# A change to a kernel

A Trainium2 kernel in Tile for eight cores. Each change is traced through the code before it is run; then its result is given, and at the end why.

## The reference

~~~python
import numpy as np
import jax
import jax.numpy as jnp
def _softmax(x, axis=-1):
    return jax.nn.softmax(x, axis=axis)
def _gelu(x):
    return jax.nn.gelu(x, approximate=True)
def _silu(x):
    return jax.nn.silu(x)
def _sigmoid(x):
    return jax.nn.sigmoid(x)
def _layernorm(x, axis=-1, eps=1e-5):
    m = jnp.mean(x, axis=axis, keepdims=True)
    v = jnp.var(x, axis=axis, keepdims=True)
    return (x - m) / jnp.sqrt(v + eps)
def _scatter_add(tgt, idx, src, axis=0):
    return tgt.at[idx].add(src)
def _segment_sum(src, seg, n):
    return jax.ops.segment_sum(src, seg, n)
kernel_name = 'mk_conv_preact_d1_conv_nchw256_20b66c'
def setup_float32(seed: int = 0):
    np.random.seed(seed)
    _w = jnp.asarray
    def _rec_inputs():
        import jax
        import jax.numpy as jnp
        _gk = jax.random.key(0)
        x = -2.928e-05 + 0.1 * jax.random.normal(jax.random.fold_in(_gk, 1), (4, 256, 64, 64), jnp.float32)
        return x
    x = _rec_inputs()
    def _L0_conv_setup():
        import jax, jax.numpy as jnp
        import numpy as np
        B, C, H, W = (4, 256, 64, 64)
        CI = C // 2
        EPS = 1e-05
        key = jax.random.key(0)
        ks = jax.random.split(key, 3)
        return {'x': jax.random.normal(ks[0], (B, C, H, W), dtype=jnp.float32) * 0.1, 'g_w': jax.random.normal(ks[1], (CI, C), dtype=jnp.float32) * 0.05, 'g_b': jnp.zeros((CI,), dtype=jnp.float32), 'W_w': jax.random.normal(ks[2], (C, CI), dtype=jnp.float32) * 0.05, 'W_b': jnp.zeros((C,), dtype=jnp.float32), 'gamma': jnp.ones((C,), dtype=jnp.float32), 'beta': jnp.zeros((C,), dtype=jnp.float32)}
    _L0_conv_all = _L0_conv_setup()
    _L0_conv_in = {k: v for k, v in _L0_conv_all.items() if k in ('g_w', 'g_b', 'W_w', 'W_b', 'gamma', 'beta', )}
    del _L0_conv_all
    return {
        "x": x,
        "L0_conv_g_w": _L0_conv_in["g_w"],
        "L0_conv_g_b": _L0_conv_in["g_b"],
        "L0_conv_W_w": _L0_conv_in["W_w"],
        "L0_conv_W_b": _L0_conv_in["W_b"],
        "L0_conv_gamma": _L0_conv_in["gamma"],
        "L0_conv_beta": _L0_conv_in["beta"],
    }
def reference_float32(x, L0_conv_g_w, L0_conv_g_b, L0_conv_W_w, L0_conv_W_b, L0_conv_gamma, L0_conv_beta):
    import jax
    import jax.numpy as jnp
    def _L0_conv_ref(x, g_w, g_b, W_w, W_b, gamma, beta):
        import jax, jax.numpy as jnp
        import numpy as np
        B, C, H, W = (4, 256, 64, 64)
        CI = C // 2
        EPS = 1e-05
        b, c, h, w = x.shape
        n = h * w
        ci = g_w.shape[0]
        g_x = jnp.einsum('oc,bchw->bohw', g_w, x) + g_b[None, :, None, None]
        g_x = g_x.reshape(b, ci, n).transpose(0, 2, 1)
        theta = x.reshape(b, c, n).transpose(0, 2, 1)
        phi = x.reshape(b, c, n)
        f = jnp.einsum('bnc,bcm->bnm', theta, phi)
        attn = jax.nn.softmax(f, axis=-1)
        y = jnp.einsum('bnm,bmc->bnc', attn, g_x)
        y = y.transpose(0, 2, 1).reshape(b, ci, h, w)
        wy = jnp.einsum('oc,bchw->bohw', W_w, y) + W_b[None, :, None, None]
        mean = wy.mean(axis=(0, 2, 3))
        var = wy.var(axis=(0, 2, 3))
        wy = (wy - mean[None, :, None, None]) * jax.lax.rsqrt(var[None, :, None, None] + EPS)
        wy = wy * gamma[None, :, None, None] + beta[None, :, None, None]
        return wy + x
    def _gn(v, G=32, eps=1e-5):
        B_, C_, H_, W_ = v.shape
        g = v.reshape(B_, G, C_ // G, H_, W_)
        m = jnp.mean(g, axis=(2, 3, 4), keepdims=True)
        s = jnp.var(g, axis=(2, 3, 4), keepdims=True)
        return ((g - m) / jnp.sqrt(s + eps)).reshape(v.shape)
    def _ln_c(v, eps=1e-6):
        m = jnp.mean(v, axis=1, keepdims=True)
        s = jnp.var(v, axis=1, keepdims=True)
        return (v - m) / jnp.sqrt(s + eps)
    def _ln_t(v, eps=1e-5):
        m = jnp.mean(v, axis=-1, keepdims=True)
        s = jnp.var(v, axis=-1, keepdims=True)
        return (v - m) / jnp.sqrt(s + eps)
    def _to_tokens(v):
        B_, C_, H_, W_ = v.shape
        return v.reshape(B_, C_, H_ * W_).transpose(0, 2, 1)
    def _from_tokens(t, like):
        B_, C_, H_, W_ = like.shape
        return t.transpose(0, 2, 1).reshape(B_, C_, H_, W_)
    x = x + _L0_conv_ref(_gn(x), L0_conv_g_w, L0_conv_g_b, L0_conv_W_w, L0_conv_W_b, L0_conv_gamma, L0_conv_beta)
    return x
_drawn_inputs = setup_float32
def setup_float32(seed=0):
    import zlib
    import numpy as np
    out = dict(_drawn_inputs(seed))
    spreads = {'L0_conv_g_b': (0.0, 0.1),
     'L0_conv_W_b': (0.0, 0.1),
     'L0_conv_gamma': (1.0, 0.2),
     'L0_conv_beta': (0.0, 0.1)}
    factors = {}
    for name, (base, spread) in spreads.items():
        noise = np.random.default_rng([zlib.crc32(name.encode()), seed]).standard_normal(out[name].shape)
        drawn = base * np.exp(spread * noise) if base else spread * noise
        out[name] = jnp.asarray(drawn.astype(out[name].dtype))
    for name, factor in factors.items():
        out[name] = (out[name] * factor).astype(out[name].dtype)
    return out
def setup_inputs():
    return {k: jnp.asarray(v).astype(jnp.bfloat16) for k, v in setup_float32(0).items()}
def reference(**inputs):
    out = reference_float32(**{k: v.astype(jnp.float32) for k, v in inputs.items()})
    return jax.tree.map(lambda v: v.astype(jnp.bfloat16), out)
~~~

## The kernel

This version passes the check below.

~~~python
import numpy as np
import concourse.bass as bass
from concourse import mybir
F32 = mybir.dt.float32
BF = mybir.dt.bfloat16
AF = mybir.ActivationFunctionType
ALU = mybir.AluOpType
AX = mybir.AxisListType
PS = bass.MemoryType.PSUM
NP = 4096
NQ = 2048
def input_shard_spec():
    return {}
def kernel(tc, ins, outs):
    nc = tc.nc
    x, out = ins["x"], outs[0]
    xv = x.rearrange("b (h p) y w -> p b h (y w)", p=128)
    ov = out.rearrange("b (h p) y w -> p b h (y w)", p=128)
    consts = np.zeros((128, 256), np.float32)
    consts[:, :128] = np.eye(128)
    consts[:, 128:] = (np.arange(128)[:, None] // 8 == np.arange(128)[None, :] // 8) / 8.0
    cten = nc.inline_tensor(consts, name="consts")
    with tc.tile_pool(name="keep", bufs=1) as kp, tc.tile_pool(name="wk", bufs=3) as wk, \
            tc.tile_pool(name="sm", bufs=4) as sm, \
            tc.tile_pool(name="pf", bufs=2, space=PS) as pf, \
            tc.tile_pool(name="pa", bufs=2, space=PS) as pa, \
            tc.tile_pool(name="pm", bufs=1, space=PS) as pm:
        pid = nc.sync.partition_id()
        batch = pid // 2
        half = pid % 2
        xs = kp.tile([128, 2, NP], BF, name="xs")
        for s in range(4):
            off = ((half + s // 2) % 2) * 2048 + (s % 2) * 1024
            nc.sync.dma_start(out=xs[:, :, s * 1024:(s + 1) * 1024],
                              in_=xv[:, bass.ds(batch, 1), :, bass.ds(off, 1024)])
        cs = kp.tile([128, 256], F32, name="cs")
        nc.scalar.dma_start(out=cs[:], in_=cten[:])
        gwr = kp.tile([128, 256], BF, name="gwr")
        nc.scalar.dma_start(out=gwr[:], in_=ins["L0_conv_g_w"][:, :])
        wwr = kp.tile([128, 2, 128], BF, name="wwr")
        nc.scalar.dma_start(out=wwr[:], in_=ins["L0_conv_W_w"].rearrange("(h p) c -> p h c", p=128))
        gb2 = kp.tile([128, 2, 2], BF, name="gb2")
        nc.scalar.dma_start(out=gb2[:, 0, :], in_=ins["L0_conv_gamma"].rearrange("(h p) -> p h", p=128))
        nc.scalar.dma_start(out=gb2[:, 1, :], in_=ins["L0_conv_beta"].rearrange("(h p) -> p h", p=128))
        idb = kp.tile([128, 128], BF, name="idb")
        nc.vector.tensor_copy(idb[:], cs[:, :128])
        ones = kp.tile([128, 1], F32, name="ones")
        nc.vector.memset(ones[:], 1.0)
        mh = kp.tile([128, 2], F32, name="mh")
        nc.vector.memset(mh[:], -0.5)
        st = kp.tile([128, 2, 8, 6], F32, name="st")
        for k in range(8):
            for h in range(2):
                nc.vector.bn_stats(st[:, h, k, :], xs[:, h, k * 512:(k + 1) * 512])
        mv = kp.tile([128, 2, 2], F32, name="mv")
        for h in range(2):
            nc.vector.bn_aggr(mv[:, h, :], st[:, h].rearrange("p k s -> p (k s)"))
            nc.vector.scalar_tensor_tensor(mv[:, h, 1:2], mv[:, h, 0:1], mv[:, h, 0:1], mv[:, h, 1:2], op0=ALU.mult, op1=ALU.add)
        pg = pm.tile([128, 512], F32, name="misc", tag="misc")
        nc.tensor.matmul(pg[:, :4], cs[:, 128:256], mv[:].rearrange("p h s -> p (h s)"), start=True, stop=True)
        gm = kp.tile([128, 2, 2], F32, name="gm")
        nc.vector.tensor_copy(gm[:].rearrange("p h s -> p (h s)"), pg[:, :4])
        ab = kp.tile([128, 2, 2], F32, name="ab")
        va = kp.tile([128, 2], F32, name="va")
        nc.vector.tensor_tensor(va[:], gm[:, :, 0], gm[:, :, 0], ALU.mult)
        nc.vector.tensor_tensor(va[:], gm[:, :, 1], va[:], ALU.subtract)
        nc.vector.tensor_scalar(va[:], va[:], 1e-5, None, op0=ALU.add)
        nc.gpsimd.tensor_tensor(ab[:, 0, :], va[:], mh[:], ALU.pow)
        nc.vector.scalar_tensor_tensor(ab[:, 1, :], gm[:, :, 0], -1.0, ab[:, 0, :], op0=ALU.mult, op1=ALU.mult)
        u = kp.tile([128, 2, NP], BF, name="u")
        for k in range(4):
            for h in range(2):
                sl = slice(k * 1024, (k + 1) * 1024)
                nc.vector.tensor_scalar(u[:, h, sl], xs[:, h, sl], ab[:, 0, h:h + 1], ab[:, 1, h:h + 1], op0=ALU.mult, op1=ALU.add)
        gwT = kp.tile([128, 2, 128], BF, name="gwT")
        WT = kp.tile([128, 2, 128], BF, name="WT")
        WTf = kp.tile([128, 2, 128], F32, name="WTf")
        for h in range(2):
            pt = pm.tile([128, 512], F32, name="misc", tag="misc")
            ptb = pt[:].bitcast(BF)
            nc.tensor.transpose(ptb[:, :128], gwr[:, h * 128:(h + 1) * 128], idb[:])
            nc.tensor.transpose(ptb[:, 128:256], wwr[:, h, :], idb[:])
            nc.vector.tensor_copy(gwT[:, h, :], ptb[:, :128])
            nc.vector.tensor_copy(WT[:, h, :], ptb[:, 128:256])
            nc.vector.tensor_copy(WTf[:, h, :], ptb[:, 128:256])
        gk = kp.tile([128, 32, 132], BF, name="gk")
        nc.vector.memset(gk[:, :, 128:129], 1.0)
        for kk in range(8):
            pt = pm.tile([128, 512], F32, name="misc", tag="misc")
            for j in range(4):
                k = kk * 4 + j
                for h in range(2):
                    nc.tensor.matmul(pt[:, j * 128:(j + 1) * 128], u[:, h, k * 128:(k + 1) * 128], gwT[:, h, :], start=(h == 0), stop=(h == 1))
            nc.scalar.copy(gk[:, kk * 4:kk * 4 + 4, :128], pt[:].rearrange("p (j c) -> p j c", j=4))
        yT = kp.tile([128, NQ], BF, name="yT")
        pG = pm.tile([128, 512], F32, name="pG")
        for t in range(16):
            qs = slice(t * 128, (t + 1) * 128)
            acc = [pa.tile([128, 512], F32, name="acc", tag="acc") for _ in range(2)]
            nm = sm.tile([128, 4], F32, name="nm")
            for c in range(4):
                f = pf.tile([128, 1024], F32, name="f", tag="f")
                for n in range(2):
                    for h in range(2):
                        cs_ = c * 1024 + n * 512
                        nc.tensor.matmul(f[:, n * 512:(n + 1) * 512], u[:, h, qs], u[:, h, cs_:cs_ + 512], start=(h == 0), stop=(h == 1))
                nc.vector.tensor_reduce(nm[:, c:c + 1], f[:], axis=AX.X, op=ALU.max, negate=True)
                e = wk.tile([128, 1024], BF, name="e")
                nc.scalar.activation(e[:], f[:], AF.Exp, bias=nm[:, c:c + 1])
                et = wk.tile([128, 8, 128], BF, name="et")
                nc.sync.dma_start_transpose(out=et[:], in_=e[:])
                for j in range(8):
                    nc.tensor.matmul(acc[c // 2][:, (c % 2) * 256:(c % 2) * 256 + 129], et[:, j, :], gk[:, c * 8 + j, :129], start=(j == 0), stop=(j == 7))
            nmx = sm.tile([128, 1], F32, name="nmx")
            nc.vector.tensor_reduce(nmx[:], nm[:], axis=AX.X, op=ALU.min)
            ek = sm.tile([128, 4], F32, name="ek")
            nc.scalar.activation(ek[:], nm[:], AF.Exp, bias=nmx[:], scale=-1.0)
            yn = wk.tile([128, 132], F32, name="yn")
            nc.vector.tensor_scalar(yn[:, :129], acc[0][:, :129], ek[:, 0:1], None, op0=ALU.mult)
            for c in range(1, 4):
                nc.vector.scalar_tensor_tensor(yn[:, :129], acc[c // 2][:, (c % 2) * 256:(c % 2) * 256 + 129], ek[:, c:c + 1], yn[:, :129], op0=ALU.mult, op1=ALU.add)
            rd = sm.tile([128, 1], F32, name="rd")
            nc.vector.reciprocal(rd[:], yn[:, 128:129])
            y = wk.tile([128, 132], BF, name="y")
            nc.vector.tensor_scalar(y[:, :128], yn[:, :128], rd[:], None, op0=ALU.mult)
            nc.vector.memset(y[:, 128:129], 1.0)
            nc.tensor.matmul(pG[:, :129], y[:, :128], y[:, :129], start=(t == 0), stop=(t == 15))
            pt = pm.tile([128, 512], F32, name="misc", tag="misc")
            ptb = pt[:].bitcast(BF)
            nc.tensor.transpose(ptb[:, :128], y[:, :128], idb[:])
            nc.vector.tensor_copy(yT[:, qs], ptb[:, :128])
        gmsg = kp.tile([128, 136], F32, name="gmsg")
        nc.vector.memset(gmsg[:], 0.0)
        nc.vector.tensor_copy(gmsg[:, :129], pG[:, :129])
        nc.vector.tensor_copy(gmsg[:, 129:133], ab[:].rearrange("p s h -> p (s h)"))
        gall = kp.tile([128, 8, 136], F32, name="gall")
        yall = kp.tile([128, 8, NQ], BF, name="yall")
        with tc.collective(replica_groups=[list(range(8))], shared_outs=[gall[:], yall[:]], sems=2) as cc:
            r0, r1 = cc.sems
            cc.remote_dma_broadcast_einops(gall[:], gmsg[:], remote_sem=r0, repeat="R p f -> S p R f")
            cc.remote_dma_broadcast_einops(yall[:], yT[:], remote_sem=r1, repeat="R p f -> S p R f")
            cc.wait_inc(r0, 16, acquire=[gall[:]])
            cc.wait_inc(r1, 16, acquire=[yall[:]])
        Gs = kp.tile([128, 129], F32, name="Gs")
        nc.vector.tensor_reduce(Gs[:], gall[:, :, :129].rearrange("p r f -> p f r"), axis=AX.X, op=ALU.add)
        nc.vector.tensor_scalar(Gs[:], Gs[:], 1.0 / (4 * NP), None, op0=ALU.mult)
        pt = pm.tile([128, 512], F32, name="misc", tag="misc")
        nc.tensor.matmul(pt[:, :256], Gs[:, :128], WTf[:].rearrange("p h o -> p (h o)"), start=True, stop=True)
        pr = kp.tile([128, 256], F32, name="pr")
        nc.vector.tensor_tensor(pr[:], pt[:, :256], WTf[:].rearrange("p h o -> p (h o)"), ALU.mult)
        pt = pm.tile([128, 512], F32, name="misc", tag="misc")
        for h in range(2):
            nc.tensor.matmul(pt[:, h:h + 1], pr[:, h * 128:(h + 1) * 128], ones[:], start=True, stop=True)
            nc.tensor.matmul(pt[:, 2 + h:3 + h], WTf[:, h, :], Gs[:, 128:129], start=True, stop=True)
        em = kp.tile([128, 4], F32, name="em")
        nc.vector.tensor_copy(em[:], pt[:, :4])
        vr = kp.tile([128, 2], F32, name="vr")
        nc.vector.tensor_tensor(vr[:], em[:, 2:4], em[:, 2:4], ALU.mult)
        nc.vector.tensor_tensor(vr[:], em[:, 0:2], vr[:], ALU.subtract)
        sc = kp.tile([128, 2], F32, name="sc")
        nc.vector.tensor_scalar(vr[:], vr[:], 1e-5, None, op0=ALU.add)
        nc.gpsimd.tensor_tensor(sc[:], vr[:], mh[:], ALU.pow)
        nc.vector.tensor_tensor(sc[:], sc[:], gb2[:, 0, :], ALU.mult)
        tb = kp.tile([128, 2], F32, name="tb")
        nc.vector.tensor_tensor(tb[:], sc[:], em[:, 2:4], ALU.mult)
        nc.vector.tensor_tensor(tb[:], gb2[:, 1, :], tb[:], ALU.subtract)
        for b in range(4):
            for h in range(2):
                A = sm.tile([128, 2], F32, name="A")
                nc.vector.tensor_scalar(A[:, 0:1], gall[:, 2 * b, 129 + h:130 + h], 1.0, None, op0=ALU.add)
                nc.vector.tensor_tensor(A[:, 1:2], gall[:, 2 * b, 131 + h:132 + h], tb[:, h:h + 1], ALU.add)
                for q in range(4):
                    xr = wk.tile([128, 1024], BF, name="xr")
                    nc.sync.dma_start(out=xr[:], in_=xv[:, b, h, q * 1024:(q + 1) * 1024])
                    nc.vector.tensor_scalar(xr[:], xr[:], A[:, 0:1], A[:, 1:2], op0=ALU.mult, op1=ALU.add)
                    f = pf.tile([128, 1024], F32, name="f", tag="f")
                    for n in range(2):
                        nc.tensor.matmul(f[:, n * 512:(n + 1) * 512], WT[:, h, :], yall[:, 2 * b + q // 2, (q % 2) * 1024 + n * 512:(q % 2) * 1024 + n * 512 + 512], start=True, stop=True)
                    o = wk.tile([128, 1024], BF, name="o")
                    nc.vector.scalar_tensor_tensor(o[:], f[:], sc[:, h:h + 1], xr[:], op0=ALU.mult, op1=ALU.add)
                    nc.scalar.dma_start(out=ov[:, b, h, q * 1024:(q + 1) * 1024], in_=o[:])
~~~

## The check

Each version is built for the chip and then run in the instruction-level simulator with its race detector on. The run must end, and the outputs must be finite and agree with the reference within bounds. A version can fail by a data race, a semaphore race, a deadlock, NaN or inf, wrong values, a read of memory that it has not written, or a refusal by the build. The simulator fills memory that was never written with NaN and refuses most reads of bytes that still belong to an earlier tile. Tile gives a tile its slot at its first write; tiles of one tag take their slots in the order in which the code first writes them, while other ready work may be reordered; a deadlock over slots is found when the kernel is built.

## Change 1, to the kernel above

~~~diff
--- before.py
+++ after.py
@@ -1,14 +1,18 @@
 import numpy as np
 import concourse.bass as bass
 from concourse import mybir
+from concourse.libnrt import get_dma_mask_from_physical, logical_to_physical_core_id, PhysicalAddress
 F32 = mybir.dt.float32
 BF = mybir.dt.bfloat16
 AF = mybir.ActivationFunctionType
 ALU = mybir.AluOpType
 AX = mybir.AxisListType
 PS = bass.MemoryType.PSUM
+POOL = mybir.EngineType.Pool
 NP = 4096
-NQ = 2048
+NTOT = 4 * NP
+S_SH, T_SH, N_MID = 46.0, -34.0, 256.0
+DIRECT = {0: [0, 1, 4, 5], 1: [1, 4, 5], 2: [2, 3, 6, 7], 3: [3, 6, 7], 4: [6, 7], 5: [6, 7], 6: [], 7: []}
 def input_shard_spec():
     return {}
 def kernel(tc, ins, outs):
@@ -16,24 +20,32 @@
     x, out = ins["x"], outs[0]
     xv = x.rearrange("b (h p) y w -> p b h (y w)", p=128)
     ov = out.rearrange("b (h p) y w -> p b h (y w)", p=128)
-    consts = np.zeros((128, 256), np.float32)
-    consts[:, :128] = np.eye(128)
-    consts[:, 128:] = (np.arange(128)[:, None] // 8 == np.arange(128)[None, :] // 8) / 8.0
+    consts = np.zeros((128, 5, 128), np.float32)
+    consts[:, 0] = np.eye(128)
+    avg = (np.arange(128)[:, None] // 8 == np.arange(128)[None, :] // 8) / 8.0
+    consts[:, 1] = avg
+    consts[:, 2] = avg / 4
+    consts[:, 3] = avg / 4096
+    consts[:, 4] = -0.5
     cten = nc.inline_tensor(consts, name="consts")
-    with tc.tile_pool(name="keep", bufs=1) as kp, tc.tile_pool(name="wk", bufs=3) as wk, \
+    with tc.tile_pool(name="keep", bufs=1) as kp, tc.tile_pool(name="wk", bufs=2) as wk, \
             tc.tile_pool(name="sm", bufs=4) as sm, \
             tc.tile_pool(name="pf", bufs=2, space=PS) as pf, \
-            tc.tile_pool(name="pa", bufs=2, space=PS) as pa, \
-            tc.tile_pool(name="pm", bufs=1, space=PS) as pm:
-        pid = nc.sync.partition_id()
+            tc.tile_pool(name="pa", bufs=4, space=PS) as pa:
+        def ftile():
+            return pf.tile([128, 1024], F32, name="f", tag="f")
+        def atile():
+            return pa.tile([128, 512], F32, name="acc", tag="acc")
+        pid = nc.partition_id()
         batch = pid // 2
         half = pid % 2
+        nhalf = (pid + 1) % 2
+        offs = [half * 2048, half * 2048 + 1024, nhalf * 1024 + 1024, nhalf * 3072]
         xs = kp.tile([128, 2, NP], BF, name="xs")
-        for s in range(4):
-            off = ((half + s // 2) % 2) * 2048 + (s % 2) * 1024
-            nc.sync.dma_start(out=xs[:, :, s * 1024:(s + 1) * 1024],
-                              in_=xv[:, bass.ds(batch, 1), :, bass.ds(off, 1024)])
-        cs = kp.tile([128, 256], F32, name="cs")
+        for g in range(4):
+            nc.sync.dma_start(out=xs[:, :, g * 1024:(g + 1) * 1024],
+                              in_=xv[:, bass.ds(batch, 1), :, bass.ds(offs[g], 1024)])
+        cs = kp.tile([128, 5, 128], F32, name="cs")
         nc.scalar.dma_start(out=cs[:], in_=cten[:])
         gwr = kp.tile([128, 256], BF, name="gwr")
         nc.scalar.dma_start(out=gwr[:], in_=ins["L0_conv_g_w"][:, :])
@@ -42,140 +54,253 @@
         gb2 = kp.tile([128, 2, 2], BF, name="gb2")
         nc.scalar.dma_start(out=gb2[:, 0, :], in_=ins["L0_conv_gamma"].rearrange("(h p) -> p h", p=128))
         nc.scalar.dma_start(out=gb2[:, 1, :], in_=ins["L0_conv_beta"].rearrange("(h p) -> p h", p=128))
+        xr = kp.tile([128, 3, 2, NP], BF, name="xr")
         idb = kp.tile([128, 128], BF, name="idb")
-        nc.vector.tensor_copy(idb[:], cs[:, :128])
+        nc.vector.tensor_copy(idb[:], cs[:, 0])
+        mhalf = kp.tile([128, 128], BF, name="mhalf")
+        nc.vector.tensor_copy(mhalf[:], cs[:, 4])
         ones = kp.tile([128, 1], F32, name="ones")
         nc.vector.memset(ones[:], 1.0)
+        oneb = kp.tile([128, 1], BF, name="oneb")
+        nc.vector.memset(oneb[:], 1.0)
         mh = kp.tile([128, 2], F32, name="mh")
         nc.vector.memset(mh[:], -0.5)
-        st = kp.tile([128, 2, 8, 6], F32, name="st")
-        for k in range(8):
-            for h in range(2):
-                nc.vector.bn_stats(st[:, h, k, :], xs[:, h, k * 512:(k + 1) * 512])
-        mv = kp.tile([128, 2, 2], F32, name="mv")
-        for h in range(2):
-            nc.vector.bn_aggr(mv[:, h, :], st[:, h].rearrange("p k s -> p (k s)"))
-            nc.vector.scalar_tensor_tensor(mv[:, h, 1:2], mv[:, h, 0:1], mv[:, h, 0:1], mv[:, h, 1:2], op0=ALU.mult, op1=ALU.add)
-        pg = pm.tile([128, 512], F32, name="misc", tag="misc")
-        nc.tensor.matmul(pg[:, :4], cs[:, 128:256], mv[:].rearrange("p h s -> p (h s)"), start=True, stop=True)
-        gm = kp.tile([128, 2, 2], F32, name="gm")
-        nc.vector.tensor_copy(gm[:].rearrange("p h s -> p (h s)"), pg[:, :4])
-        ab = kp.tile([128, 2, 2], F32, name="ab")
-        va = kp.tile([128, 2], F32, name="va")
-        nc.vector.tensor_tensor(va[:], gm[:, :, 0], gm[:, :, 0], ALU.mult)
-        nc.vector.tensor_tensor(va[:], gm[:, :, 1], va[:], ALU.subtract)
-        nc.vector.tensor_scalar(va[:], va[:], 1e-5, None, op0=ALU.add)
-        nc.gpsimd.tensor_tensor(ab[:, 0, :], va[:], mh[:], ALU.pow)
-        nc.vector.scalar_tensor_tensor(ab[:, 1, :], gm[:, :, 0], -1.0, ab[:, 0, :], op0=ALU.mult, op1=ALU.mult)
-        u = kp.tile([128, 2, NP], BF, name="u")
-        for k in range(4):
-            for h in range(2):
-                sl = slice(k * 1024, (k + 1) * 1024)
-                nc.vector.tensor_scalar(u[:, h, sl], xs[:, h, sl], ab[:, 0, h:h + 1], ab[:, 1, h:h + 1], op0=ALU.mult, op1=ALU.add)
+        wbias = kp.tile([128, 1], F32, name="wbias")
+        nc.vector.memset(wbias[:], T_SH - N_MID / 2)
         gwT = kp.tile([128, 2, 128], BF, name="gwT")
         WT = kp.tile([128, 2, 128], BF, name="WT")
         WTf = kp.tile([128, 2, 128], F32, name="WTf")
         for h in range(2):
-            pt = pm.tile([128, 512], F32, name="misc", tag="misc")
+            pt = atile()
             ptb = pt[:].bitcast(BF)
             nc.tensor.transpose(ptb[:, :128], gwr[:, h * 128:(h + 1) * 128], idb[:])
             nc.tensor.transpose(ptb[:, 128:256], wwr[:, h, :], idb[:])
             nc.vector.tensor_copy(gwT[:, h, :], ptb[:, :128])
             nc.vector.tensor_copy(WT[:, h, :], ptb[:, 128:256])
             nc.vector.tensor_copy(WTf[:, h, :], ptb[:, 128:256])
+        st = kp.tile([128, 10, 6], F32, name="st")
+        sa = kp.tile([128, 3, 2], F32, name="sa")
+        for g in range(4):
+            for k in range(2):
+                c0 = g * 1024 + k * 512
+                nc.vector.bn_stats(st[:, g * 2 + k, :], xs[:, 0, c0:c0 + 512])
+                if g == 3:
+                    nc.vector.bn_stats(st[:, 8 + k, :], xs[:, 1, c0:c0 + 512])
+            if g < 3:
+                junk = wk.tile([128, 1024], BF, name="junk", tag="o", bufs=3)
+                sl = slice(g * 1024, (g + 1) * 1024)
+                nc.scalar.activation(junk[:], xs[:, 1, sl], AF.Identity, accum_out=sa[:, g, 0:1])
+                junk = wk.tile([128, 1024], BF, name="junk", tag="o", bufs=3)
+                nc.scalar.activation(junk[:], xs[:, 1, sl], AF.Square, accum_out=sa[:, g, 1:2])
+        mv = kp.tile([128, 2, 2], F32, name="mv")
+        nc.vector.bn_aggr(mv[:, 0, :], st[:, 0:8].rearrange("p k s -> p (k s)"))
+        nc.vector.bn_aggr(mv[:, 1, :], st[:, 8:10].rearrange("p k s -> p (k s)"))
+        msq = kp.tile([128, 2, 1], F32, name="msq")
+        nc.vector.tensor_tensor(msq[:], mv[:, :, 0:1], mv[:, :, 0:1], ALU.mult)
+        nc.vector.tensor_tensor(mv[:, :, 1:2], mv[:, :, 1:2], msq[:], ALU.add)
+        pg = atile()
+        nc.tensor.matmul(pg[:, 0:2], cs[:, 1], mv[:, 0, :], start=True, stop=True)
+        for g in range(3):
+            nc.tensor.matmul(pg[:, 2:4], cs[:, 3], sa[:, g, :], start=(g == 0), stop=False)
+        nc.tensor.matmul(pg[:, 2:4], cs[:, 2], mv[:, 1, :], start=False, stop=True)
+        gm = kp.tile([128, 2, 2], F32, name="gm")
+        nc.vector.tensor_copy(gm[:].rearrange("p h s -> p (h s)"), pg[:, :4])
+        ab = kp.tile([128, 2, 2], F32, name="ab")
+        va = kp.tile([128, 2], F32, name="va")
+        nc.vector.tensor_tensor(va[:], gm[:, :, 0], gm[:, :, 0], ALU.mult)
+        nc.vector.scalar_tensor_tensor(va[:], gm[:, :, 1], 1e-5, va[:], op0=ALU.add, op1=ALU.subtract)
+        nc.gpsimd.tensor_tensor(ab[:, 0, :], va[:], mh[:], ALU.pow)
+        nc.vector.scalar_tensor_tensor(ab[:, 1, :], gm[:, :, 0], -1.0, ab[:, 0, :], op0=ALU.mult, op1=ALU.mult)
+        UP = kp.tile([128, 16384], BF, name="UP")
+        u = UP[:, 0:8192].rearrange("p (h n) -> p h n", h=2)
+        phr = UP[:, 8192:16384].bitcast(F32)
+        rb = kp.tile([128, 32], F32, name="rb")
+        nn = kp.tile([128, 32], F32, name="nn")
+        wcol = kp.tile([128, 32], F32, name="wcol")
         gk = kp.tile([128, 32, 132], BF, name="gk")
-        nc.vector.memset(gk[:, :, 128:129], 1.0)
-        for kk in range(8):
-            pt = pm.tile([128, 512], F32, name="misc", tag="misc")
-            for j in range(4):
-                k = kk * 4 + j
+        for g in (0, 2, 1, 3):
+            sl = slice(g * 1024, (g + 1) * 1024)
+            for h in range(2):
+                nc.vector.tensor_scalar(u[:, h, sl], xs[:, h, sl], ab[:, 0, h:h + 1], ab[:, 1, h:h + 1], op0=ALU.mult, op1=ALU.add)
+            u2 = wk.tile([128, 2, 1024], BF, name="u2", tag="fs")
+            nc.scalar.activation(u2[:], u[:, :, sl], AF.Square)
+            pn = atile()
+            for k in range(8):
                 for h in range(2):
-                    nc.tensor.matmul(pt[:, j * 128:(j + 1) * 128], u[:, h, k * 128:(k + 1) * 128], gwT[:, h, :], start=(h == 0), stop=(h == 1))
-            nc.scalar.copy(gk[:, kk * 4:kk * 4 + 4, :128], pt[:].rearrange("p (j c) -> p j c", j=4))
-        yT = kp.tile([128, NQ], BF, name="yT")
-        pG = pm.tile([128, 512], F32, name="pG")
-        for t in range(16):
-            qs = slice(t * 128, (t + 1) * 128)
-            acc = [pa.tile([128, 512], F32, name="acc", tag="acc") for _ in range(2)]
-            nm = sm.tile([128, 4], F32, name="nm")
-            for c in range(4):
-                f = pf.tile([128, 1024], F32, name="f", tag="f")
-                for n in range(2):
+                    nc.tensor.matmul(pn[:, k:k + 1], u2[:, h, k * 128:(k + 1) * 128], oneb[:], start=(h == 0), stop=(h == 1))
+            ts = slice(g * 8, (g + 1) * 8)
+            nc.vector.tensor_copy(nn[:, ts], pn[:, :8])
+            nc.vector.tensor_scalar(rb[:, ts], pn[:, :8], -0.5, S_SH, op0=ALU.mult, op1=ALU.add)
+            nc.scalar.activation(wcol[:, ts], nn[:, ts], AF.Exp, bias=wbias[:], scale=0.5)
+            if g < 3:
+                f = ftile()
+                for k in range(2):
                     for h in range(2):
-                        cs_ = c * 1024 + n * 512
-                        nc.tensor.matmul(f[:, n * 512:(n + 1) * 512], u[:, h, qs], u[:, h, cs_:cs_ + 512], start=(h == 0), stop=(h == 1))
-                nc.vector.tensor_reduce(nm[:, c:c + 1], f[:], axis=AX.X, op=ALU.max, negate=True)
-                e = wk.tile([128, 1024], BF, name="e")
-                nc.scalar.activation(e[:], f[:], AF.Exp, bias=nm[:, c:c + 1])
-                et = wk.tile([128, 8, 128], BF, name="et")
-                nc.sync.dma_start_transpose(out=et[:], in_=e[:])
-                for j in range(8):
-                    nc.tensor.matmul(acc[c // 2][:, (c % 2) * 256:(c % 2) * 256 + 129], et[:, j, :], gk[:, c * 8 + j, :129], start=(j == 0), stop=(j == 7))
-            nmx = sm.tile([128, 1], F32, name="nmx")
-            nc.vector.tensor_reduce(nmx[:], nm[:], axis=AX.X, op=ALU.min)
-            ek = sm.tile([128, 4], F32, name="ek")
-            nc.scalar.activation(ek[:], nm[:], AF.Exp, bias=nmx[:], scale=-1.0)
-            yn = wk.tile([128, 132], F32, name="yn")
-            nc.vector.tensor_scalar(yn[:, :129], acc[0][:, :129], ek[:, 0:1], None, op0=ALU.mult)
-            for c in range(1, 4):
-                nc.vector.scalar_tensor_tensor(yn[:, :129], acc[c // 2][:, (c % 2) * 256:(c % 2) * 256 + 129], ek[:, c:c + 1], yn[:, :129], op0=ALU.mult, op1=ALU.add)
-            rd = sm.tile([128, 1], F32, name="rd")
-            nc.vector.reciprocal(rd[:], yn[:, 128:129])
-            y = wk.tile([128, 132], BF, name="y")
-            nc.vector.tensor_scalar(y[:, :128], yn[:, :128], rd[:], None, op0=ALU.mult)
-            nc.vector.memset(y[:, 128:129], 1.0)
-            nc.tensor.matmul(pG[:, :129], y[:, :128], y[:, :129], start=(t == 0), stop=(t == 15))
-            pt = pm.tile([128, 512], F32, name="misc", tag="misc")
-            ptb = pt[:].bitcast(BF)
-            nc.tensor.transpose(ptb[:, :128], y[:, :128], idb[:])
-            nc.vector.tensor_copy(yT[:, qs], ptb[:, :128])
-        gmsg = kp.tile([128, 136], F32, name="gmsg")
-        nc.vector.memset(gmsg[:], 0.0)
-        nc.vector.tensor_copy(gmsg[:, :129], pG[:, :129])
-        nc.vector.tensor_copy(gmsg[:, 129:133], ab[:].rearrange("p s h -> p (s h)"))
-        gall = kp.tile([128, 8, 136], F32, name="gall")
-        yall = kp.tile([128, 8, NQ], BF, name="yall")
-        with tc.collective(replica_groups=[list(range(8))], shared_outs=[gall[:], yall[:]], sems=2) as cc:
-            r0, r1 = cc.sems
-            cc.remote_dma_broadcast_einops(gall[:], gmsg[:], remote_sem=r0, repeat="R p f -> S p R f")
-            cc.remote_dma_broadcast_einops(yall[:], yT[:], remote_sem=r1, repeat="R p f -> S p R f")
-            cc.wait_inc(r0, 16, acquire=[gall[:]])
-            cc.wait_inc(r1, 16, acquire=[yall[:]])
+                        nc.tensor.matmul(f[:, k * 512:(k + 1) * 512], mhalf[:], u2[:, h, k * 512:(k + 1) * 512], start=(h == 0), stop=(h == 1))
+                nc.scalar.copy(phr[:, sl], f[:])
+            f = ftile()
+            for k in range(8):
+                for h in range(2):
+                    nc.tensor.matmul(f[:, k * 128:(k + 1) * 128], u[:, h, g * 1024 + k * 128:g * 1024 + (k + 1) * 128], gwT[:, h, :], start=(h == 0), stop=(h == 1))
+            nc.vector.tensor_tensor(gk[:, ts, 0:128], f[:].rearrange("p (k c) -> p k c", k=8),
+                                    wcol[:, ts].unsqueeze(2).broadcast_to([128, 8, 128]), ALU.mult)
+            nc.vector.tensor_copy(gk[:, ts, 128:129], wcol[:, ts].unsqueeze(2))
+        for b in range(3):
+            for h in range(2):
+                nc.sync.dma_start(out=xr[:, b, h, :], in_=xv[:, b + 1, h, :])
+        psend = kp.tile([128, 16, 129], F32, name="psend")
+        precv = kp.tile([128, 16, 129], F32, name="precv")
+        yT = kp.tile([128, 4, 512], BF, name="yT")
+        msg = kp.tile([128, 8], F32, name="msg")
+        abm = kp.tile([128, 4], F32, name="abm")
+        aball = kp.tile([128, 8, 4], F32, name="aball")
+        msgall = kp.tile([128, 8, 8], F32, name="msgall")
+        yring = [kp.tile([128, 4, 132], BF, name=f"yr{i}") for i in range(2)]
+        for i in range(2):
+            nc.gpsimd.memset(yring[i][:, :, 128:129], 1.0)
+        nc.gpsimd.memset(msgall[:], 0.0)
+        nc.gpsimd.memset(aball[:], 0.0)
+        nc.gpsimd.memset(msg[:], 0.0)
+        nc.vector.tensor_copy(abm[:], ab[:].rearrange("p s h -> p (s h)"))
         Gs = kp.tile([128, 129], F32, name="Gs")
-        nc.vector.tensor_reduce(Gs[:], gall[:, :, :129].rearrange("p r f -> p f r"), axis=AX.X, op=ALU.add)
-        nc.vector.tensor_scalar(Gs[:], Gs[:], 1.0 / (4 * NP), None, op0=ALU.mult)
-        pt = pm.tile([128, 512], F32, name="misc", tag="misc")
-        nc.tensor.matmul(pt[:, :256], Gs[:, :128], WTf[:].rearrange("p h o -> p (h o)"), start=True, stop=True)
-        pr = kp.tile([128, 256], F32, name="pr")
-        nc.vector.tensor_tensor(pr[:], pt[:, :256], WTf[:].rearrange("p h o -> p (h o)"), ALU.mult)
-        pt = pm.tile([128, 512], F32, name="misc", tag="misc")
-        for h in range(2):
-            nc.tensor.matmul(pt[:, h:h + 1], pr[:, h * 128:(h + 1) * 128], ones[:], start=True, stop=True)
-            nc.tensor.matmul(pt[:, 2 + h:3 + h], WTf[:, h, :], Gs[:, 128:129], start=True, stop=True)
-        em = kp.tile([128, 4], F32, name="em")
-        nc.vector.tensor_copy(em[:], pt[:, :4])
-        vr = kp.tile([128, 2], F32, name="vr")
-        nc.vector.tensor_tensor(vr[:], em[:, 2:4], em[:, 2:4], ALU.mult)
-        nc.vector.tensor_tensor(vr[:], em[:, 0:2], vr[:], ALU.subtract)
-        sc = kp.tile([128, 2], F32, name="sc")
-        nc.vector.tensor_scalar(vr[:], vr[:], 1e-5, None, op0=ALU.add)
-        nc.gpsimd.tensor_tensor(sc[:], vr[:], mh[:], ALU.pow)
-        nc.vector.tensor_tensor(sc[:], sc[:], gb2[:, 0, :], ALU.mult)
-        tb = kp.tile([128, 2], F32, name="tb")
-        nc.vector.tensor_tensor(tb[:], sc[:], em[:, 2:4], ALU.mult)
-        nc.vector.tensor_tensor(tb[:], gb2[:, 1, :], tb[:], ALU.subtract)
-        for b in range(4):
+        T = {}
+        def column(j):
+            cj = slice(j * 512, (j + 1) * 512)
+            blocks = []
+            for (a, b), t in list(T.items()):
+                if b == j:
+                    blocks.append([(a * 4 + c, lambda q, t=t, c=c: t[:, q, c, :]) for c in range(4)])
+            for b in DIRECT[j]:
+                e = wk.tile([128, 4, 512], BF, name="e", bufs=3)
+                for tt in range(2):
+                    f = ftile()
+                    for i in range(2):
+                        k0 = b * 512 + (tt * 2 + i) * 128
+                        for h in range(2):
+                            nc.tensor.matmul(f[:, i * 512:(i + 1) * 512], u[:, h, k0:k0 + 128], u[:, h, cj], start=(h == 0), stop=(h == 1))
+                    fs = wk.tile([128, 2, 512], F32, name="fs", tag="fs")
+                    nc.vector.tensor_tensor(fs[:], f[:].rearrange("p (i n) -> p i n", i=2),
+                                            phr[:, cj].unsqueeze(1).broadcast_to([128, 2, 512]), ALU.add)
+                    for i in range(2):
+                        kt = b * 4 + tt * 2 + i
+                        nc.scalar.activation(e[:, tt * 2 + i, :], fs[:, i, :], AF.Exp, bias=rb[:, kt:kt + 1])
+                if b != j:
+                    t = wk.tile([128, 4, 4, 128], BF, name="T", bufs=10)
+                    nc.sync.dma_start_transpose(out=t[:].rearrange("p q c r -> p (q c) r"), in_=e[:].rearrange("p t n -> p (t n)"))
+                    T[(j, b)] = t
+                blocks.append([(b * 4 + t_, lambda q, e=e, t_=t_: e[:, t_, q * 128:(q + 1) * 128]) for t_ in range(4)])
+            acc = [atile(), atile()]
+            tiles = [kt for blk in blocks for kt in blk]
+            for n, (kt, lhs) in enumerate(tiles):
+                for q in range(4):
+                    nc.tensor.matmul(acc[q // 2][:, (q % 2) * 256:(q % 2) * 256 + 129], lhs(q), gk[:, kt, :129],
+                                     start=(n == 0 and q % 2 == 0), stop=(n == len(tiles) - 1 and q % 2 == 1))
+            return [a[:].rearrange("p (q c) -> p q c", q=2)[:, :, 0:129] for a in acc]
+        def finish(j, acc):
+            s = j - 4
+            y32 = wk.tile([128, 4, 129], F32, name="y32")
+            for i in range(2):
+                nc.vector.tensor_tensor(y32[:, 2 * i:2 * i + 2, :], acc[i], precv[:, s * 4 + 2 * i:s * 4 + 2 * i + 2, :], ALU.add)
+            rd = sm.tile([128, 4, 1], F32, name="rd")
+            nc.vector.reciprocal(rd[:], y32[:, :, 128:129])
+            y = yring[s % 2]
+            nc.vector.tensor_tensor(y[:, :, 0:128], y32[:, :, 0:128], rd[:].broadcast_to([128, 4, 128]), ALU.mult)
+            f = ftile()
+            fb = f[:, 0:512].bitcast(BF)
+            for q in range(4):
+                nc.tensor.transpose(fb[:, q * 128:(q + 1) * 128], y[:, q, 0:128], idb[:])
+            for q in range(4):
+                nc.tensor.matmul(f[:, 512:641], y[:, q, 0:128], y[:, q, 0:129], start=(q == 0), stop=(q == 3))
+            nc.scalar.copy(yT[:, s, :], fb[:, 0:512])
+            if s == 0:
+                nc.vector.tensor_copy(Gs[:], f[:, 512:641])
+            else:
+                nc.vector.tensor_tensor(Gs[:], Gs[:], f[:, 512:641], ALU.add)
+        for j in range(4):
+            acc = column(j)
+            for i in range(2):
+                nc.vector.tensor_copy(psend[:, j * 4 + 2 * i:j * 4 + 2 * i + 2, :], acc[i])
+        acc4 = column(4)
+        acc5 = column(5)
+        yall = UP[:].rearrange("p (r n) -> p r n", r=8)
+        with tc.collective(replica_groups=[list(range(8))],
+                           shared_outs=[precv[:], aball[:], UP[:], msgall[:]], sems=4) as cc:
+            r_ex, r_ab, r_y, r_m = cc.sems
+            def arms():
+                for arm in tc.SwitchCoreId([POOL], n=128):
+                    log = arm.logical
+                    base = log - log % 8
+                    def to(r):
+                        me = logical_to_physical_core_id(log, 0)
+                        ph = logical_to_physical_core_id(base + r, 0)
+                        pa_ = PhysicalAddress.from_phys(ph)
+                        mask = 0xFFFF if ph == me else get_dma_mask_from_physical(me, ph)
+                        return dict(pid=pa_.pnc, routing_id=pa_.rid, dma_engine_mask=mask)
+                    n0 = 0
+                    for r in range(8):
+                        a_, b_ = logical_to_physical_core_id(base + r, 0), logical_to_physical_core_id(base, 0)
+                        n0 += 16 if a_ == b_ else bin(get_dma_mask_from_physical(a_, b_)).count("1")
+                    yield log % 8, to, n0
+            for rank, to, n0 in arms():
+                peer = rank ^ 1
+                d1 = 0 if rank % 2 else 8
+                cc.remote_dma(precv[:, d1:d1 + 8, :], psend[:, 0:8, :], remote_sem=r_ex, **to(peer))
+                d2 = 8 if rank % 2 else 0
+                cc.remote_dma(precv[:, d2:d2 + 8, :], psend[:, 8:16, :], remote_sem=r_ex, **to(peer))
+                cc.remote_dma(aball[:, rank, :], abm[:], remote_sem=r_ab, **to(0))
+                cc.wait_inc(r_ex, 32, acquire=[precv[:]])
+                if rank == 0:
+                    cc.wait_inc(r_ab, n0, acquire=[aball[:]])
+            finish(4, acc4)
+            finish(5, acc5)
+            finish(6, column(6))
+            finish(7, column(7))
+            for rank, to, n0 in arms():
+                for s in range(4):
+                    cc.remote_dma(yall[:, rank, s * 512:(s + 1) * 512], yT[:, s, :], remote_sem=r_y, **to(0))
+                if rank == 0:
+                    cc.wait_inc(r_y, 4 * n0, acquire=[UP[:]])
+            pt = atile()
+            nc.tensor.matmul(pt[:, :256], Gs[:, :128], WTf[:].rearrange("p h o -> p (h o)"), start=True, stop=True)
+            pr = kp.tile([128, 256], F32, name="pr")
+            nc.vector.tensor_tensor(pr[:], pt[:, :256], WTf[:].rearrange("p h o -> p (h o)"), ALU.mult)
+            pt = atile()
             for h in range(2):
-                A = sm.tile([128, 2], F32, name="A")
-                nc.vector.tensor_scalar(A[:, 0:1], gall[:, 2 * b, 129 + h:130 + h], 1.0, None, op0=ALU.add)
-                nc.vector.tensor_tensor(A[:, 1:2], gall[:, 2 * b, 131 + h:132 + h], tb[:, h:h + 1], ALU.add)
-                for q in range(4):
-                    xr = wk.tile([128, 1024], BF, name="xr")
-                    nc.sync.dma_start(out=xr[:], in_=xv[:, b, h, q * 1024:(q + 1) * 1024])
-                    nc.vector.tensor_scalar(xr[:], xr[:], A[:, 0:1], A[:, 1:2], op0=ALU.mult, op1=ALU.add)
-                    f = pf.tile([128, 1024], F32, name="f", tag="f")
-                    for n in range(2):
-                        nc.tensor.matmul(f[:, n * 512:(n + 1) * 512], WT[:, h, :], yall[:, 2 * b + q // 2, (q % 2) * 1024 + n * 512:(q % 2) * 1024 + n * 512 + 512], start=True, stop=True)
-                    o = wk.tile([128, 1024], BF, name="o")
-                    nc.vector.scalar_tensor_tensor(o[:], f[:], sc[:, h:h + 1], xr[:], op0=ALU.mult, op1=ALU.add)
-                    nc.scalar.dma_start(out=ov[:, b, h, q * 1024:(q + 1) * 1024], in_=o[:])
+                nc.tensor.matmul(pt[:, h:h + 1], pr[:, h * 128:(h + 1) * 128], ones[:], start=True, stop=True)
+                nc.tensor.matmul(pt[:, 2 + h:3 + h], WTf[:, h, :], Gs[:, 128:129], start=True, stop=True)
+            nc.vector.tensor_scalar(msg[:, 0:4], pt[:, :4], 1.0 / NTOT, None, op0=ALU.mult)
+            for rank, to, n0 in arms():
+                cc.remote_dma(msgall[:, rank, :], msg[:], remote_sem=r_m, **to(0))
+                if rank == 0:
+                    cc.wait_inc(r_m, n0, acquire=[msgall[:]])
+        with tc.If(pid == 0):
+            em = kp.tile([128, 4], F32, name="em")
+            nc.vector.tensor_reduce(em[:], msgall[:, :, 0:4].rearrange("p r f -> p f r"), axis=AX.X, op=ALU.add)
+            vr = kp.tile([128, 2], F32, name="vr")
+            nc.vector.tensor_tensor(vr[:], em[:, 2:4], em[:, 2:4], ALU.mult)
+            nc.vector.scalar_tensor_tensor(vr[:], em[:, 0:2], 1e-5, vr[:], op0=ALU.add, op1=ALU.subtract)
+            sc = kp.tile([128, 2], F32, name="sc")
+            nc.gpsimd.tensor_tensor(sc[:], vr[:], mh[:], ALU.pow)
+            nc.vector.tensor_tensor(sc[:], sc[:], gb2[:, 0, :], ALU.mult)
+            tb = kp.tile([128, 2], F32, name="tb")
+            nc.vector.tensor_tensor(tb[:], sc[:], em[:, 2:4], ALU.mult)
+            nc.vector.tensor_tensor(tb[:], gb2[:, 1, :], tb[:], ALU.subtract)
+            A1 = kp.tile([128, 4, 4], F32, name="A1")
+            for b in range(4):
+                nc.vector.tensor_scalar(A1[:, b, 0:2], aball[:, 2 * b, 0:2], 1.0, None, op0=ALU.add)
+                nc.vector.tensor_tensor(A1[:, b, 2:4], aball[:, 2 * b, 2:4], tb[:], ALU.add)
+            SRC = {2: (0, 0), 3: (0, 1), 1: (1, 0), 0: (1, 1)}
+            for b in range(4):
+                for gg in range(4):
+                    rr, part = SRC[gg]
+                    for h in range(2):
+                        sl = slice(gg * 1024, (gg + 1) * 1024)
+                        src = xs[:, h, sl] if b == 0 else xr[:, b - 1, h, sl]
+                        o = wk.tile([128, 1024], BF, name="o", tag="o", bufs=3)
+                        nc.vector.tensor_scalar(o[:], src, A1[:, b, h:h + 1], A1[:, b, 2 + h:3 + h], op0=ALU.mult, op1=ALU.add)
+                        f = ftile()
+                        for n in range(2):
+                            c0 = part * 1024 + n * 512
+                            nc.tensor.matmul(f[:, n * 512:(n + 1) * 512], WT[:, h, :], yall[:, 2 * b + rr, c0:c0 + 512], start=True, stop=True)
+                        nc.vector.scalar_tensor_tensor(o[:], f[:], sc[:, h:h + 1], o[:], op0=ALU.mult, op1=ALU.add)
+                        nc.sync.dma_start(out=ov[:, b, h, sl], in_=o[:])
~~~

### Trace

**Step 1. The diff, hunk by hunk.**
- Header: adds core-id helpers, `POOL`, shift constants and the `DIRECT` table; drops `NQ`.
- Constants: `cs` becomes [128,5,128].
- Pools: `pm` goes, `pa` has 4 buffers, `wk` has 2, with overrides for "o" (3), "e" (3) and "T" (10).
- Input: `offs` gives each core its own column order; `xr` holds three batches.
- Statistics: split between `bn_stats` and ScalarE `accum_out`, summed in `pg`.
- `UP` holds `u` and `phr`, later `yall`; `gk` is weighted by `wcol`.
- Attention: `column` and `finish` replace the 16-query loop, with transposed tiles kept in `T`.
- Exchange: one collective, four semaphores, per-core arms.
- Tail: only under `tc.If(pid == 0)`.

**Step 2. Column order and exchange.** Even cores have `offs` 0, 1024, 2048, 3072. Odd cores have 2048, 3072, 1024, 0. The largest slice ends at 4096, in bounds. Name the chunks A, B, C, D. Even local order is A,B,C,D; odd is C,D,B,A. An even core sends `psend[:, 0:8]` (A) with `d1 = 8`. The odd peer's s=2,3 is its last chunk, A. The second half, B, lands at 0, which is s=0,1, B. An odd core sends C to 0, where the even peer's s=0,1 is C. The placement agrees.

**Step 3. Does every key reach every query once?** On an even core, column 0 has keys 0,1,4,5. Column 1 has T(0,1) plus 1,4,5. Columns 2 and 3 have 2,3,6,7. Columns 4 and 5 have T from 0,1 plus 6,7. Columns 6 and 7 have only T from 2,3,4,5. So A sees A,C; B sees B,D; C sees A,D; D sees B,C. The odd core, by the same table in its order, gives C: C,B; D: D,A; B: C,A; A: D,B. The unions are all four chunks, with no repeat.

**Step 4. Is a transposed tile the right operand?** `e` is exp(f − nₙ/2 − nₘ/2 + 46), symmetric in key and query. Flattened, block index is t*4+c. The DMA transpose gives `t[:, q, c, :]` with partitions in query subblock c and free index in key tile q. Reused in column b, partitions are keys `a*4+c` and the free axis is query tile q. That matches `gk[:, kt]` and `lhs(q)`. `phr` exists only for g<3, columns 0 to 3071; the last direct column is 5, ending at 3072.

**Step 5. Range.** The diagonal of `e` is near exp(46). `wcol` is exp(n/2 − 162). For n from about 170 to 370 the denominator runs from exp(−31) to exp(69). Both fit fp32, and bf16 has the same exponent range. The scale cancels in the division.

**Step 6. PSUM groups.** In `acc`, `start` is set at n=0 for even q only. The Trainium skill's PSUM page says that `first_mm` clears the bits of the whole bank on the quadrants written, and later groups with disjoint columns overwrite where bits are clear. q=1 at column 256 therefore overwrites at n=0 and adds afterwards. In `pg`, columns 0:2 finish before the `start` on 2:4; data stay. This needs the PE order as written, which the same-bank tracking with TensorE queue order gives. Banks: `pf` 2×2 plus `pa` 4 makes 8.

**Step 7. Statistics.** The h=1 sums use avg/4096 for three chunks and avg/4 on the last chunk's mean and mean square. Together they average over 4096 columns. `va` is (Ex² + 1e-5) − m².

**Step 8. Can the slots lock?** Column 0 makes four `e` tiles with three slots. The fourth, e(0,5), needs e(0,0) released. Its readers are the first 16 `acc` matmuls, which need no e(0,5). The score matmuls for block 5 ahead of them need `f` slots, freed by the adds into two `fs` slots, which are freed by the exps of block 4. So the PE reaches the `acc` matmuls and the slot frees. `T` has 14 tiles on 10 slots. The eleventh, T(4,6), can follow T(0,1), dead after column 1. The twelfth, T(4,7), can follow T(2,3), dead after column 3. The thirteenth, T(5,6), can follow T(0,4), read by column 4's matmuls, which do not read T(5,6), and the fourteenth follows T(1,4). `acc4` and `acc5` hold all four `pa` slots; `column(6)` follows `finish(4, acc4)`. No cycle appears.

**Step 9. SBUF in bytes.** keep: `xs` 16384, `xr` 49152, `UP` 32768, `gk` 8448, `psend` and `precv` 16512, `yT` 4096, `cs` 2560, `yring` 2112, remaining tiles with 32-byte rounding 6784; total 138816. wk: o 6144, fs 8192, e 12288, T 40960, y32 4160; total 71744. sm: 128. The sum is 210688. The SBUF page gives about 208 KiB usable, so about 2,100 bytes remain. It fits narrowly.

**Step 10. Does `yall` overwrite live `u`?** `UP` is in `shared_outs`. Its last reads are column 5's score matmuls and adds, in code before the collective. Columns 6 and 7 have empty `DIRECT` lists and read only `T` and `gk`. The handshake for shared buffers stands after those reads. `aball` and `msgall` are zeroed before the collective too.

**Step 11. Semaphore counts.** `r_ex` gets two copies from the peer and waits 32, that is 16 each. The sends raise `r_ab`, `r_m` and `r_y` only on rank 0, which waits `n0`, `n0` and `4 * n0`. `n0` sums the masks' bit counts. Each wait needs the full total, so partial increments cannot satisfy it. The 32 is right if the mask to the adjacent core names 16 engines; the helper's body is not printed. Both peers send before waiting, so no cyclic wait.

**Step 12. Tail.** `SRC` sends chunks 2,3 to the even rank's halves and 1,0 to the odd rank's, matching step 2. `xs` on core 0 is batch 0 in natural order; `xr[:, b-1]` holds the others. `msg` is linear in `Gs`, so summing eight ranks gives the mean and second moment. Only core 0 writes `out`; whether other cores' outputs are compared is not printed.

**Step 13. Legality.** GpSimd has only SBUF operands. VectorE takes one PSUM tensor each time (`acc[i]` with `precv`, `f` with `phr`, `f` with `Gs`). BF16 reads of PSUM at `fb` are allowed, and its transposes write even, contiguous runs. `yring` ones are written before `finish`.

**Step 14. Weighing.** No certain fault was found. The riskiest access is the remote write into `UP`; `shared_outs=[precv[:], aball[:], UP[:], msgall[:]]` with the empty `DIRECT` entries for 6 and 7 closes it. Remaining doubts are the 32 count, the narrow SBUF margin and the single writing core. The forecast is a pass.

Verdict before the run: it passes the check (chance of passing: 77 in 100).

### Result

The version passed the check.

## Why change 1 passed

A near version produced NaN or inf:

~~~text
concourse.bass_interp.WorkerFailure: Worker process crashed during simulation: 2 (exit code 1), 3 (exit code 1), 4 (exit code 1), 5 (exit code 1), 6 (exit code 1), 7 (exit code 1), 8 (exit code 1)
Worker 2 raised bass_rust.NonfiniteError: UP_197 has 128 nonfinite elements, 0.1953125%
(The other workers' errors are in this exception's `raised`, and on stderr.)
~~~

From that version to this one:

~~~diff
--- before.py
+++ after.py
@@ -37,5 +37,5 @@
         def atile():
             return pa.tile([128, 512], F32, name="acc", tag="acc")
-        pid = nc.sync.partition_id()
+        pid = nc.partition_id()
         batch = pid // 2
         half = pid % 2
@@ -274,32 +274,33 @@
                 if rank == 0:
                     cc.wait_inc(r_m, n0, acquire=[msgall[:]])
-        em = kp.tile([128, 4], F32, name="em")
-        nc.vector.tensor_reduce(em[:], msgall[:, :, 0:4].rearrange("p r f -> p f r"), axis=AX.X, op=ALU.add)
-        vr = kp.tile([128, 2], F32, name="vr")
-        nc.vector.tensor_tensor(vr[:], em[:, 2:4], em[:, 2:4], ALU.mult)
-        nc.vector.scalar_tensor_tensor(vr[:], em[:, 0:2], 1e-5, vr[:], op0=ALU.add, op1=ALU.subtract)
-        sc = kp.tile([128, 2], F32, name="sc")
-        nc.gpsimd.tensor_tensor(sc[:], vr[:], mh[:], ALU.pow)
-        nc.vector.tensor_tensor(sc[:], sc[:], gb2[:, 0, :], ALU.mult)
-        tb = kp.tile([128, 2], F32, name="tb")
-        nc.vector.tensor_tensor(tb[:], sc[:], em[:, 2:4], ALU.mult)
-        nc.vector.tensor_tensor(tb[:], gb2[:, 1, :], tb[:], ALU.subtract)
-        A1 = kp.tile([128, 4, 4], F32, name="A1")
-        for b in range(4):
-            nc.vector.tensor_scalar(A1[:, b, 0:2], aball[:, 2 * b, 0:2], 1.0, None, op0=ALU.add)
-            nc.vector.tensor_tensor(A1[:, b, 2:4], aball[:, 2 * b, 2:4], tb[:], ALU.add)
-        SRC = {2: (0, 0), 3: (0, 1), 1: (1, 0), 0: (1, 1)}
-        for b in range(4):
-            for gg in range(4):
-                rr, part = SRC[gg]
-                for h in range(2):
-                    sl = slice(gg * 1024, (gg + 1) * 1024)
-                    src = xs[:, h, sl] if b == 0 else xr[:, b - 1, h, sl]
-                    o = wk.tile([128, 1024], BF, name="o", tag="o", bufs=3)
-                    nc.vector.tensor_scalar(o[:], src, A1[:, b, h:h + 1], A1[:, b, 2 + h:3 + h], op0=ALU.mult, op1=ALU.add)
-                    f = ftile()
-                    for n in range(2):
-                        c0 = part * 1024 + n * 512
-                        nc.tensor.matmul(f[:, n * 512:(n + 1) * 512], WT[:, h, :], yall[:, 2 * b + rr, c0:c0 + 512], start=True, stop=True)
-                    nc.vector.scalar_tensor_tensor(o[:], f[:], sc[:, h:h + 1], o[:], op0=ALU.mult, op1=ALU.add)
-                    nc.sync.dma_start(out=ov[:, b, h, sl], in_=o[:])
+        with tc.If(pid == 0):
+            em = kp.tile([128, 4], F32, name="em")
+            nc.vector.tensor_reduce(em[:], msgall[:, :, 0:4].rearrange("p r f -> p f r"), axis=AX.X, op=ALU.add)
+            vr = kp.tile([128, 2], F32, name="vr")
+            nc.vector.tensor_tensor(vr[:], em[:, 2:4], em[:, 2:4], ALU.mult)
+            nc.vector.scalar_tensor_tensor(vr[:], em[:, 0:2], 1e-5, vr[:], op0=ALU.add, op1=ALU.subtract)
+            sc = kp.tile([128, 2], F32, name="sc")
+            nc.gpsimd.tensor_tensor(sc[:], vr[:], mh[:], ALU.pow)
+            nc.vector.tensor_tensor(sc[:], sc[:], gb2[:, 0, :], ALU.mult)
+            tb = kp.tile([128, 2], F32, name="tb")
+            nc.vector.tensor_tensor(tb[:], sc[:], em[:, 2:4], ALU.mult)
+            nc.vector.tensor_tensor(tb[:], gb2[:, 1, :], tb[:], ALU.subtract)
+            A1 = kp.tile([128, 4, 4], F32, name="A1")
+            for b in range(4):
+                nc.vector.tensor_scalar(A1[:, b, 0:2], aball[:, 2 * b, 0:2], 1.0, None, op0=ALU.add)
+                nc.vector.tensor_tensor(A1[:, b, 2:4], aball[:, 2 * b, 2:4], tb[:], ALU.add)
+            SRC = {2: (0, 0), 3: (0, 1), 1: (1, 0), 0: (1, 1)}
+            for b in range(4):
+                for gg in range(4):
+                    rr, part = SRC[gg]
+                    for h in range(2):
+                        sl = slice(gg * 1024, (gg + 1) * 1024)
+                        src = xs[:, h, sl] if b == 0 else xr[:, b - 1, h, sl]
+                        o = wk.tile([128, 1024], BF, name="o", tag="o", bufs=3)
+                        nc.vector.tensor_scalar(o[:], src, A1[:, b, h:h + 1], A1[:, b, 2 + h:3 + h], op0=ALU.mult, op1=ALU.add)
+                        f = ftile()
+                        for n in range(2):
+                            c0 = part * 1024 + n * 512
+                            nc.tensor.matmul(f[:, n * 512:(n + 1) * 512], WT[:, h, :], yall[:, 2 * b + rr, c0:c0 + 512], start=True, stop=True)
+                        nc.vector.scalar_tensor_tensor(o[:], f[:], sc[:, h:h + 1], o[:], op0=ALU.mult, op1=ALU.add)
+                        nc.sync.dma_start(out=ov[:, b, h, sl], in_=o[:])
~~~

The easiest break is core 0 being the only core that gets the peers' y. Every send into `yall` uses `**to(0)`, and the acquire of `UP[:]` stands under `if rank == 0`. On the other seven cores `UP` still holds `u` in its first 8192 columns and `phr`, fp32 bits, in the next 6144; the last 2048 are unwritten. `with tc.If(pid == 0):` keeps the tail's matmuls off those leftovers.

The near version ran that tail on every core. The message lists workers 2 to 8, likely the seven cores other than core 0. 128 elements at 0.1953125% makes 65536, one [128, 512] operand, the shape of `yall[:, 2 * b + rr, c0:c0 + 512]`. Ranks 0 to 3 of `yall` lie over `u`; b = 2 and b = 3 read the `phr` half as bf16. `mhalf` gives all partitions the same row, so one fp32 low half with an all-ones exponent gives 128 bad elements: likely that, since an unwritten operand would be NaN throughout. The unwritten last 2048 bf16 columns would be met at b = 3.

The rule comes from the code: a buffer filled only on one rank may be read by matmuls like the tail's on the others only if what it still holds there is written and finite, and even then it is not the peers' data. `nc.partition_id()` replaces the sync-only id along with the branch; no run shows it alone. On core 0 the later reads of `UP` wait for `4 * n0`.

On a chip. No chip run of this version is shown, and a pass in the simulator leaves that open.

The trace in hindsight. The forecast was right. Steps 11 and 12 held the needed facts, sends raised "only on rank 0" and a tail run only by core 0, but never joined them: without the branch the others would read `u` and `phr` as y. Step 14 named the write into `UP` instead.

Step 11's "Both peers send before waiting, so no cyclic wait" is false in its reason: `cc.wait_inc` executes nothing here; the later reads of `precv` in `finish` wait.

Step 5's norm range, step 10's "handshake" and step 11's mask size rested on guesses or unprinted lines. The result settles that the pools fit in SBUF and, in the simulator, the count of 32 and that core 0 alone writing `out` suffices.

To carry over. When an exchange changes from a broadcast to sends to one rank, check that every later read of the destination runs on that rank only, and what the buffer still holds on the others.
